# A change to a kernel

A Trainium2 kernel in raw Bass. Each change is traced through the code before it is run; then its result is given, and at the end why.

## The inputs

From the reference program:

~~~python
kernel_name = 'mk_macaron_d2_jaxref_r8_83d8ac'
~~~

The reference program's inputs, by name, type and shape:

~~~text
L0_attn_x: float32 [16, 512, 128]
L0_attn_Wq: float32 [128, 128]
L0_attn_bq: float32 [128]
L0_attn_Wk: float32 [128, 128]
L0_attn_bk: float32 [128]
L0_attn_Wv: float32 [128, 128]
L0_attn_bv: float32 [128]
L0_attn_Wo: float32 [128, 128]
L0_attn_bo: float32 [128]
L0_ffn_router_w: float32 [128, 8]
L0_ffn_w1: float32 [8, 128, 256]
L0_ffn_w3: float32 [8, 128, 256]
L0_ffn_w2: float32 [8, 256, 128]
L1_attn_ln_w: float32 [128]
L1_attn_ln_b: float32 [128]
L1_attn_W_qkv: float32 [128, 384]
L1_attn_b_qkv: float32 [384]
L1_attn_W_proj: float32 [128, 128]
L1_attn_b_proj: float32 [128]
L1_ffn_Wg: float32 [128, 8]
L1_ffn_bg: float32 [8]
L1_ffn_W1: float32 [8, 128, 512]
L1_ffn_b1: float32 [8, 512]
L1_ffn_W2: float32 [8, 512, 128]
L1_ffn_b2: float32 [8, 128]
~~~

## The kernel

This version passes the check below. Parts that the changes do not touch are left out, as marked.

~~~python
from contextlib import ExitStack
import concourse.bass as bass
from concourse import mybir
ALU = mybir.AluOpType
ACT = mybir.ActivationFunctionType
F32 = mybir.dt.float32
F16 = mybir.dt.float16
BF16 = mybir.dt.bfloat16
AX = mybir.AxisListType.X
P = 128
D = 128
T = 512
NS = T // P
NH = 16
DH = D // NH
NG = 4
HG = NH // NG
ST = P // HG
MROW = 3 * DH
E = 8
# ... lines 21 to 23 left out
HB = NB // 2
PADL = WIN
TP = NB * QB
TK = PADL + TP
WS = 64.0
LN_EPS = 1e-5
# ... lines 30 to 35 stand in the diff
CH = {"ffn0": 2, "ffn1": 4}
LEAD = {"ffn0": 3, "ffn1": 3}
def kind(n):
    return KIND[n // SLOTS]
def is_ffn(n):
    return kind(n).startswith("ffn")
FF = [n for n in range(MAINS) if is_ffn(n)]
AT = [n for n in range(MAINS) if not is_ffn(n)]
CBASE = [sum(E * CH[kind(m)] for m in FF if m < n) for n in range(MAINS + 1)]
LNBASE = [sum(2 if kind(m) == "full" else 1 for m in range(n)) for n in range(MAINS + 1)]
C0 = E * CH["ffn0"]
TILES = {"win": NB // HB, "full": NS}
# ... lines 48 to 54 stand in the diff
    BODIES = SEQS // SLOTS
    F0, F1 = w1.shape[2], W1.shape[2]
    assert x.shape[1:] == (T, D) and F0 == CH["ffn0"] * P and F1 == CH["ffn1"] * P and SEQS % SLOTS == 0
    nc.disable_value_cache = True
    ctx = ExitStack()
    with ctx:
        def sb(name, shape, dt=F32):
            return ctx.enter_context(nc.sbuf_tensor(name, shape, dt))
        def sem(name):
            return ctx.enter_context(nc.semaphore(name))
# ... lines 65 to 71 left out
        wo = sb("wo", [P, 2, 2, D], F16)
        wr = sb("wr", [P, 2, 2, E], F16)
        b2s = sb("b2s", [2 * E, 2, D], F16)
# ... lines 75 to 79 left out
        bob = sb("bob", [P, 2, D])
        bgb = sb("bgb", [P, E])
        lnwb = sb("lnwb", [P, D])
        lnbb = sb("lnbb", [P, D])
        tri = sb("tri", [P, E, E])
        ident = sb("ident", [P, P])
        ident16 = sb("ident16", [P, P], F16)
# ... lines 87 to 91 left out
        xw = sb("xw", [P, SLOTS, NS, D])
        xn = sb("xn", [P, SLOTS, NS, D])
        zz = sb("zz", [P, SLOTS, NS, D])
        xT = sb("xT", [P, SLOTS, 2, TK], F16)
        cT = sb("cT", [2 * E, SLOTS, T], F16)
# ... lines 97 to 102 left out
        ex = sb("ex", [P, NS, E])
        gt = sb("gt", [P, NS, E, E])
        eq = sb("eq", [P, NS, E, E])
        rank = sb("rank", [P, NS, E])
        cw = sb("cw", [P, NS, E])
        zs = sb("zs", [P, NS])
        ssum = sb("ssum", [P, NS])
        c2 = sb("c2", [P, NS, 2 * E], F16)
# ... lines 111 to 115 left out
        acc = sb("acc", [P, 2, T])
# ... lines 117 to 128 left out
        oT = sb("oT", [P, 2, TP])
        rec = sb("rec", [P, NS, HG])
        ao = sb("ao", [P, NS, NH, DH])
        aT = sb("aT", [P, 2, T], F16)
# ... lines 133 to 145 left out
        Y = ctx.enter_context(nc.psum_tensor("Y", [P, 2, T], F32))
        T0 = ctx.enter_context(nc.psum_tensor("T0", [P, T], F32))
        T1 = ctx.enter_context(nc.psum_tensor("T1", [P, T], F32))
        T0h = T0[:].bitcast(F16)
        T1h = T1[:].bitcast(F16)
# ... lines 151 to 156 left out
        NFF, NAT = len(FF), len(AT)
# ... lines 158 to 160 left out
        s_rstd = signal("rstd_ready", LNBASE[MAINS])
        s_xn = signal("norm_ready", MAINS)
        s_xt = signal("normT_in_psum", MAINS)
        s_xh = signal("normT_hi_ready", MAINS)
        s_xl = signal("normT_lo_ready", MAINS)
        s_lg = signal("logits_in_psum", NFF)
        s_ls = signal("logits_shifted", NFF)
        s_ex = signal("router_exp_ready", NFF)
        s_c2 = signal("combine_ready", NFF)
        s_cp = signal("combineT_in_psum", NFF)
        s_ct = signal("combineT_ready", NFF)
# ... lines 172 to 181 left out
        s_yc = signal("weighted_ready", NFF * E)
        s_ac = signal("accumulated", NFF * E)
        s_b2 = signal("bias2_in_psum", NFF // 2)
        s_b2c = signal("bias2_ready", NFF // 2)
        s_fin = signal("result_in_psum", MAINS)
        s_x = signal("residual_done", MAINS)
# ... lines 188 to 197 left out
        s_qm = signal("q_with_max_ready", NAT * NG)
# ... lines 199 to 201 left out
        s_o = signal("attn_outT_ready", NAT * NG)
        s_ot = signal("attn_out_in_psum", NAT * NG)
        s_ao = signal("attn_out_normed", NAT * NG)
        s_at = signal("attnT_in_psum", NAT)
        s_ah = signal("attnT_hi_ready", NAT)
        s_al = signal("attnT_lo_ready", NAT)
        s_dve = signal("vector_step", DVE_STEPS)
# ... lines 209 to 217 left out
        def count(it, s, n):
            return it * per_body[s.name] + max(n, 0) + 1
        def chunk(n, q):
            return CBASE[n] + q
        def fi(n):
            return FF.index(n)
        def ai(n):
            return AT.index(n)
        def glu(n, q):
            return fi(n) * C0 + q
        def plain(n, q):
            return (fi(n) - NFF // 2) * E * CH["ffn1"] + q
        def unit(n, g, u):
# ... lines 231 to 236 stand in the diff
            return xin[:, n % SLOTS] if n < SLOTS else xw[:, n % SLOTS]
        def flat(ap):
# ... lines 239 to 247 stand in the diff
        for k in range(F1 // F0):
            es = slice(k * E * F0 // F1, (k + 1) * E * F0 // F1)
            big.append((W1[es].rearrange("e h f -> h e f"), W1s, k * E * F0))
# ... lines 251 to 255 left out
        def _(sp):
# ... lines 257 to 267 left out
            for dst, src in little:
                sp.dma_start(dst, src).then_inc(s_ld, 16)
# ... lines 270 to 292 left out
        def _(pe):
            mm = nc.tensor.matmul
            def product(o, weights, moving, first=True, last=True, **kw):
                terms = [(0, 0), (1, 0), (0, 1)]
                for k, (i, j) in enumerate(terms):
                    ins = mm(o, weights(i), moving(j), start=first and k == 0, stop=last and k == 2, **kw)
                return ins
            def tokens(a, j):
                return xT[:, a, j, PADL:PADL + T]
            def turn(ps, src, width, ident_, at):
                return nc.tensor.transpose(ps[:, at:at + width], src, ident_)
# ... lines 304 to 309 left out
            mm(U[:, 2, 0:2 * D + E], ones[:], flat(rows[:, 4:7])[:, 0:2 * D + E], start=True, stop=True).then_inc(s_sp, 1)
# ... lines 311 to 314 left out
            for k in range(2):
                ins = mm(U[:, 3, 4 * NG + k:4 * NG + k + 1], lrow[:, k], ones[:, 0:1], start=True, stop=True)
            ins.then_inc(s_sp, 1)
            nc.tensor.transpose(Y[:, 0, 0:E * CH["ffn1"]], b1st[:], ident[0:E * CH["ffn1"], 0:E * CH["ffn1"]])\
# ... lines 319 to 338 stand in the diff
                        at = PADL + s * P
# ... lines 340 to 356 stand in the diff
                W = W1s if k == "ffn1" else w1s
                V = W2s if k == "ffn1" else w2s
                def cols(w, q):
                    return lambda i: w[:, i, q * P:(q + 1) * P]
                def gate(q):
                    if q >= 2:
                        pe.wait_ge(s_si, count(it, s_si, glu(n, q - 2) + 1))
                    product(U[:, 2 * (q % 2)], cols(w1s, q), lambda j: tokens(a, j)).then_inc(s_gt, 1)
                def up(q):
                    if k == "ffn0":
                        if q >= 2:
                            pe.wait_ge(s_pr, count(it, s_pr, glu(n, q - 2) + 1))
                        product(U[:, 2 * (q % 2) + 1], cols(w3s, q), lambda j: tokens(a, j)).then_inc(s_up, 1)
                    elif k == "ffn1":
# ... lines 371 to 413 stand in the diff
                    c = ((p % 2) * NG + p // 2) * P
                    product(U[:, bank(p)], lambda i_: wqk[:, l, i_, c:c + P], lambda j: tokens(a, j)).then_inc(s_pj, 1)
                for p in range(4):
                    project(p)
                for b in range(NS if full else NB):
                    at = PADL + b * P if full else b * QB
# ... lines 420 to 426 stand in the diff
                    pe.wait_ge(s_mx, count(it, s_mx, unit(n, g, u) - 1))
                    t, h = u // HG, g * HG + u % HG
                    if full:
                        ins = mm(U[:, u % 2], q3[:, g, t * P:(t + 1) * P], kz[:, h, PADL:PADL + T],
# ... lines 431 to 438 left out
                def scores(g, u):
                    pe.wait_ge(s_qm, count(it, s_qm, i * NG + g + 1))
# ... lines 441 to 452 left out
                def values(g, t):
                    pe.wait_ge(s_v, count(it, s_v, i + 1))
                    pe.wait_ge(s_pe, count(it, s_pe, unit(n, g, t * HG + HG)))
                    pe.wait_ge(s_o, count(it, s_o, i * NG + (g - 1 if full else g)))
                    ring = tile(n, g, t) % 2 * HG
                    for b in range(1 if full else HB):
                        for j in range(HG):
                            r, h = strip(j), g * HG + j
                            if full:
                                ins = mm(Y[r, g % 2], v4[:, t, h], pT[:, ring + j], start=t == 0,
                                         stop=t == NS - 1, tile_position=(0, ST * j))
                            else:
                                ins = mm(Y[r, t, b * QB:(b + 1) * QB], v4[:, t * HB + b, h],
                                         pT[:, ring + j, b * QB:(b + 1) * QB], start=True, stop=True,
# ... lines 467 to 472 stand in the diff
                        w = P if full else QB
                        ins = nc.tensor.transpose(T0h[:, b * w:(b + 1) * w], mp[0:w, g % 2, b], ident16[0:w, 0:w])
                    ins.then_inc(s_mt, 1)
                def turn_out(g):
                    pe.wait_ge(s_o, count(it, s_o, i * NG + g + 1))
                    pe.wait_ge(s_qm, count(it, s_qm, i * NG + min(g + 2, NG)))
                    pe.wait_ge(s_ao, count(it, s_ao, i * NG + g))
                    for s in range(NS):
                        ins = turn(T0, oT[:, g % 2, s * P:(s + 1) * P], P, ident[:], s * P)
                    ins.then_inc(s_ot, 1)
                for u in range(nu):
# ... lines 484 to 491 stand in the diff
                        if g + 1 < NG:
                            for_max(g + 1, u)
                        scores(g, u)
                        if u % HG == 1 and u > HG:
# ... lines 496 to 523 stand in the diff
            activate = nc.scalar.activation
            def copy(o, i, scale=1.0):
                return activate(o, i, ACT.Copy, scale=scale)
            for k, (_, dst, c) in enumerate(big):
                eng.wait_ge(s_big[k % 2], 16 * (k // 2 + 1))
                copy(dst[:, 0, c:c + E * F0], stage[:, k % 2], WS).then_inc(s_hs, 1)
# ... lines 530 to 544 stand in the diff
                def silu(q):
                    eng.wait_ge(s_gt, count(it, s_gt, glu(n, q) + 1))
                    eng.wait_ge(s_pr, count(it, s_pr, glu(n, q) - 3))
                    activate(act[:, q % 4], U[:, 2 * (q % 2)], ACT.Silu, scale=1 / WS).then_inc(s_si, 1)
                def spread(e):
                    eng.wait_ge(s_yc, count(it, s_yc, i * E + e - 1))
                    eng.wait_ge(s_cb, count(it, s_cb, i * E + e + 1))
                    copy(cbs[:, e % 2], T0[:]).then_inc(s_cs, 1)
# ... lines 553 to 555 left out
                for q in range(nch):
                    Q = chunk(n, q)
                    eng.wait_ge(s_dn, count(it, s_dn, Q - 3))
                    if k == "ffn0":
                        eng.wait_ge(s_pr, count(it, s_pr, glu(n, q) + 1))
# ... lines 561 to 567 stand in the diff
                        bias = b1c[:, q:q + 1]
# ... lines 569 to 582 stand in the diff
                full = k == "full"
                nu = UNITS[k]
                w = T if full else HB * QB
                def out(g):
                    eng.wait_ge(s_pv, count(it, s_pv, tile(n, g, nu // HG)))
                    eng.wait_ge(s_ot, count(it, s_ot, i * NG + g - 1))
                    if full:
                        copy(oT[:, g % 2, 0:T], Y[:, g % 2]).then_inc(s_o, 1)
                    else:
                        copy(oT[:, g % 2].rearrange("p (a b) -> p a b", a=2), Y[:, :, 0:w]).then_inc(s_o, 1)
                def biased(p):
                    eng.wait_ge(s_pj, count(it, s_pj, i * 2 * NG + p + 1))
                    eng.wait_ge(s_qk, count(it, s_qk, i * 2 * NG + p - 1))
                    c = (p % 2) * NG + p // 2
                    bias = qkb[:, l, c:c + 1]
                    activate(qk32[:, p % 2], U[:, bank(p)], ACT.Identity, bias=bias, scale=1 / WS)
# ... lines 599 to 608 stand in the diff
                        eng.wait_ge(s_sc, count(it, s_sc, unit(n, g, u) + 1))
                        eng.wait_ge(s_pv, count(it, s_pv, tile(n, g, t) - 1))
                        activate(pT[:, tile(n, g, t) % 2 * HG + j, 0:w], U[:, 2 + u % 2, 0:w], ACT.Exp, scale=SCALE)\
# ... lines 612 to 625 stand in the diff
        @block.gpsimd
        def _(pool):
            g = nc.gpsimd
            done = [0]
            def step(ins):
                done[0] += 1
                ins.then_inc(s_sg, 1)
                pool.wait_ge(s_sg, done[0])
# ... lines 634 to 667 left out
            step(g.memset(v4[:, :, :, DH:DH + 1], 1.0))
            step(g.memset(mp[:], 0.0))
            for s in loop_sems + [s_out]:
                pool.sem_inc(s, 1)
            pool.sem_inc(s_go, 1)
# ... lines 673 to 680 stand in the diff
                i, C = fi(n), CH[kind(n)]
                def accumulate(e):
                    if e == 0:
                        pool.wait_ge(s_fin, count(it, s_fin, n - 1))
                        if kind(n) == "ffn1":
                            pool.wait_ge(s_b2c, count(it, s_b2c, i - NFF // 2 + 1))
                    pool.wait_ge(s_yc, count(it, s_yc, i * E + e + 1))
                    if e == 0 and kind(n) == "ffn0":
                        g.tensor_tensor(acc[:, n % 2], zero[:], yc[:, e % 2], ALU.add).then_inc(s_ac, 1)
# ... lines 690 to 696 stand in the diff
                        pool.wait_ge(s_hi, count(it, s_hi, glu(n, q) + 1))
# ... lines 698 to 715 stand in the diff
            done = [0]
            def link(ins):
# ... lines 718 to 740 left out
            for l in range(2):
                src = smallT if l == 0 else small[:, 1]
# ... lines 743 to 761 left out
            link(vec.tensor_copy(b1c[:], Y[:, 0, 0:E * CH["ffn1"]]))
            for k, (_, dst, c) in enumerate(big):
                v.wait_ge(s_hs, k + 1)
                vec.scalar_tensor_tensor(dst[:, 1, c:c + E * F0], stage[:, k % 2], WS, dst[:, 0, c:c + E * F0],
                                         ALU.mult, ALU.subtract).then_inc(s_los, 1)
            v.wait_ge(s_los, len(big))
            v.sem_inc(s_go, 1)
            v.wait_ge(s_go, SETUP_DONE)
            steps = [0]
# ... lines 771 to 786 stand in the diff
                    step(ins)
                    vec.tensor_scalar(ve[:], mv[:, :, 1], LN_EPS, None, ALU.add).then_inc(s_var, 1)
                def normalise(dst, src):
                    for s in range(NS):
# ... lines 791 to 827 stand in the diff
                        step(vec.tensor_scalar(lg[:], logits, 1 / WS, None, ALU.mult))
                    else:
                        step(vec.scalar_tensor_tensor(lg[:], logits, 1 / WS, bcast(bgb[:], NS, 1), ALU.mult,
# ... lines 831 to 845 stand in the diff
                    step(vec.reciprocal(ssum[:], ssum[:]))
# ... lines 847 to 855 stand in the diff
                def weigh(e):
                    v.wait_ge(s_dn, count(it, s_dn, chunk(n, (e + 1) * C)))
                    v.wait_ge(s_cs, count(it, s_cs, i * E + e + 1))
                    v.wait_ge(s_ac, count(it, s_ac, i * E + e - 1))
                    vec.tensor_tensor(yc[:, e % 2], Y[:, e % 2], cbs[:, e % 2], ALU.mult).then_inc(s_yc, 1)
                def spread(e):
                    v.wait_ge(s_cb, count(it, s_cb, i * E + e + 1))
                    vec.tensor_copy(cbs[:, e % 2], T0[:]).then_inc(s_cs, 1)
                for q in range(nch):
                    Q = chunk(n, q)
                    if k == "ffn0":
                        v.wait_ge(s_si, count(it, s_si, glu(n, q) + 1))
                        v.wait_ge(s_up, count(it, s_up, Q + 1))
                        v.wait_ge(s_lo, count(it, s_lo, Q - 3))
                        vec.scalar_tensor_tensor(gated[:, Q % 4], U[:, 2 * (q % 2) + 1], 1 / WS, act[:, q % 4],
# ... lines 871 to 891 stand in the diff
                full = k == "full"
                nu = UNITS[k]
                nb, w, width = (NS, P, T) if full else (NB, QB, TP)
                def strips(p):
                    v.wait_ge(s_pb, count(it, s_pb, i * 2 * NG + p + 1))
                    g, hi_, exact, mask = p // 2, qk16[:, p % 2], qk32[:, p % 2], lom[:, p % 2:p % 2 + 1]
                    if p % 2 == 0:
                        vec.scalar_tensor_tensor(q3[:, g, 0:T], hi_, mask, exact, ALU.mult, ALU.add).then_inc(s_qk, 1)
                        return
                    vec.scalar_tensor_tensor(k3[:, g % 2], hi_, mask, exact, ALU.mult, ALU.add).then_inc(s_kt, 1)
# ... lines 902 to 909 left out
                for b in range(nb):
                    src = Y[:, 0, b * P:(b + 1) * P] if full else Y[:, b // HB, (b % HB) * P:(b % HB + 1) * P]
# ... lines 912 to 918 stand in the diff
                    if full:
                        vec.tensor_reduce(mxs[:, g % 2, j, t:t + 1], U[:, u % 2], AX, ALU.max).then_inc(s_mx, 1)
                    else:
                        vec.tensor_reduce(mxs[0:QB, g % 2, j, t * HB:(t + 1) * HB],
                                          U[0:QB, u % 2, 0:HB * P].rearrange("p (b k) -> p b k", k=P), AX,
                                          ALU.max).then_inc(s_mx, 1)
                def negate(g):
                    v.wait_ge(s_mx, count(it, s_mx, unit(n, g, nu)))
                    dst = mp[0:w, g % 2, 0:nb].rearrange("p b (j r) -> p b j r", r=ST)[:, :, :, MROW]
                    vec.tensor_scalar(dst, mxs[0:w, g % 2, :, 0:nb].rearrange("p j b -> p b j"), -1.0, None,
                                      ALU.mult).then_inc(s_mp, 1)
                def with_max(g):
# ... lines 931 to 986 stand in the diff
        'L1_attn_ln_w', 'L1_attn_ln_b', 'L1_attn_W_qkv', 'L1_attn_b_qkv', 'L1_attn_W_proj',
        'L1_attn_b_proj', 'L1_ffn_Wg', 'L1_ffn_bg', 'L1_ffn_W1', 'L1_ffn_b1', 'L1_ffn_W2', 'L1_ffn_b2']
# ... lines 989 to 1004 left out
~~~

## The check

Each version is built for the chip and then run in the instruction-level simulator with its race detector on. The run must end, and the outputs must be finite and agree with the reference within bounds. A version can fail by a data race, a semaphore race, a deadlock, NaN or inf, wrong values, a read of memory that it has not written, or a refusal by the build. The simulator fills memory that was never written with NaN and refuses most reads of bytes that still belong to an earlier tile. The race detector takes semaphore waits and drains, with what follows from them, as order. Queue order serves between TensorE's matmuls and transposes, except in the row-tile case below; on another engine it does not order a compute instruction's write after an earlier compute instruction's read, whatever the distance. It also counts as data races, when nothing orders them, two engines on one PSUM bank and 32-partition quadrant, reads included; two matmuls from different row tiles of one tiling mode into one bank and quadrant; and two Pool instructions in which different Q7 cores both read or both write the same 16 partitions, the cores being counted from each operand's start partition. A wait on an engine's compute instruction covers its earlier compute instructions. Most reads of SBUF or PSUM bytes last written under another tensor's name are refused, padding included.

## Change 1, to the kernel above

~~~diff
--- before.py
+++ after.py
@@ -30,6 +30,7 @@
 NEG = -1e30
 SCALE = DH ** -0.5
 SLOTS = 2
+POS = 16
 STAGES = 6
 MAINS = STAGES * SLOTS
 KIND = ["ffn0", "win", "ffn0", "ffn1", "full", "ffn1"]
@@ -48,7 +49,7 @@
 UNITS = {k: HG * t for k, t in TILES.items()}
 UBASE = [sum(NG * UNITS[kind(m)] for m in AT if m < n) for n in range(MAINS + 1)]
 LITTLE = 22
-DVE_STEPS = 152
+DVE_STEPS = 168
 def build(nc, x, Wq, bq, Wk, bk, Wv, bv, Wo, bo, rw0, w1, w3, w2, lnw, lnb, Wqkv, bqkv, Wproj, bproj,
           Wg, bg, W1, b1, W2, b2, out):
     SEQS = x.shape[0]
@@ -231,6 +232,11 @@
             return UBASE[n] + g * UNITS[kind(n)] + u
         def tile(n, g, t):
             return UBASE[n] // HG + g * TILES[kind(n)] + t
+        def ends(n, q):
+            per = E * CH[kind(n)] // POS
+            return q // per if q % per == per - 1 else None
+        def within(n, g, u):
+            return {UNITS[kind(n)] // 4: 3 + 3 * g, UNITS[kind(n)] * 3 // 4 - 1: 4 + 3 * g}.get(u)
         def bank(p):
             return p if p < 4 else 2 + p % 2
         def xres(n):
@@ -239,9 +245,6 @@
             return ap.rearrange("p a b -> p (a b)")
         def strip(j):
             return slice(ST * j, ST * (j + 1))
-        def walk(n, body):
-            return {("v",): 0, ("first",): 1, (0, "mid"): 2, (0, "end"): 3, (1, "mid"): 4, (1, "end"): 5,
-                    (2, "end"): 6, (3, "end"): 7}.get(body)
         block = ctx.enter_context(nc.Block())
         big = [(w1.rearrange("e h f -> h e f"), w1s, 0), (w3.rearrange("e h f -> h e f"), w3s, 0),
                (w2.rearrange("e (c f) d -> f (e c) d", f=P), w2s, 0)]
@@ -319,20 +322,42 @@
               .then_inc(s_sp, 1)
             pe.wait_ge(s_go, SETUP_DONE)
             def hook(it, n, pos):
-                m = n + 1
-                if pos == 0 and n >= 1 and is_ffn(n - 1):
-                    pe.wait_ge(s_ac, count(it, s_ac, (fi(n - 1) + 1) * E))
+                b, m = n - 1, n + 1
+                if b >= 0 and is_ffn(b) and pos == 1:
+                    pe.wait_ge(s_ac, count(it, s_ac, (fi(b) + 1) * E))
+                    if n < MAINS and is_ffn(n):
+                        pe.wait_ge(s_ct, count(it, s_ct, fi(n) + 1))
                     for s in range(NS):
-                        ins = turn(T1, acc[:, (n - 1) % 2, s * P:(s + 1) * P], P, ident[:], s * P)
+                        ins = turn(T1, acc[:, b % 2, s * P:(s + 1) * P], P, ident[:], s * P)
                     ins.then_inc(s_fin, 1)
+                if b >= 0 and not is_ffn(b):
+                    i, l = ai(b), 0 if kind(b) == "win" else 1
+                    if pos == 0:
+                        pe.wait_ge(s_o, count(it, s_o, (i + 1) * NG))
+                        if is_ffn(n):
+                            pe.wait_ge(s_ct, count(it, s_ct, fi(n) + 1))
+                        for s in range(NS):
+                            ins = turn(T1, oT[:, (NG - 1) % 2, s * P:(s + 1) * P], P, ident[:], s * P)
+                        ins.then_inc(s_ot, 1)
+                    if pos == 2:
+                        pe.wait_ge(s_ao, count(it, s_ao, (i + 1) * NG))
+                        for s in range(NS):
+                            ins = turn(T1, flat(ao[:, s]), P, ident[:], s * P)
+                        ins.then_inc(s_at, 1)
+                    if pos == 4:
+                        pe.wait_ge(s_al, count(it, s_al, i + 1))
+                        for s in range(NS):
+                            ins = product(T1[:, s * P:(s + 1) * P], lambda i_: aT[:, i_, s * P:(s + 1) * P],
+                                          lambda j: wo[:, l, j])
+                        ins.then_inc(s_fin, 1)
                 if m >= MAINS:
                     return
-                if pos == 3:
+                if pos == 9:
                     pe.wait_ge(s_xn, count(it, s_xn, m + 1))
                     for s in range(NS):
                         ins = turn(T1, xn[:, m % 2, s], P, ident[:], s * P)
                     ins.then_inc(s_xt, 1)
-                if pos == 5 and is_ffn(m):
+                if pos == 11 and is_ffn(m):
                     pe.wait_ge(s_xl, count(it, s_xl, m + 1))
                     r = 0 if kind(m) == "ffn0" else 1
                     for s in range(NS):
@@ -340,17 +365,17 @@
                         ins = product(T1[:, s * E:(s + 1) * E], lambda i: xT[:, m % 2, i, at:at + P],
                                       lambda j: wr[:, r, j])
                     ins.then_inc(s_lg, 1)
-                if pos == 7 and is_ffn(m):
-                    pe.wait_ge(s_c2, count(it, s_c2, fi(m) + 1))
-                    for s in range(NS):
-                        ins = nc.tensor.transpose(T1h[0:2 * E, s * P:(s + 1) * P], c2[:, s], ident16[:])
-                    ins.then_inc(s_cp, 1)
-            def prior_read(it, n):
+            def y_read(it, n):
                 if n and is_ffn(n - 1):
                     pe.wait_ge(s_yc, count(it, s_yc, (fi(n - 1) + 1) * E))
+                elif n:
+                    pe.wait_ge(s_o, count(it, s_o, (ai(n - 1) + 1) * NG))
+            def t0_read(it, n):
+                if n and is_ffn(n - 1):
                     pe.wait_ge(s_cs, count(it, s_cs, (fi(n - 1) + 1) * E))
                 elif n:
-                    pe.wait_ge(s_x, count(it, s_x, n))
+                    pe.wait_ge(s_qm, count(it, s_qm, (ai(n - 1) + 1) * NG))
+                    pe.wait_ge(s_ao, count(it, s_ao, (ai(n - 1) + 1) * NG - 1))
             def ffn(it, n):
                 a, k = n % 2, kind(n)
                 C, L, nch = CH[k], LEAD[k], E * CH[k]
@@ -371,43 +396,56 @@
                         if q >= 4:
                             pe.wait_ge(s_lo, count(it, s_lo, chunk(n, q - 4) + 1))
                         product(U[:, q % 4], cols(W, q), lambda j: tokens(a, j)).then_inc(s_up, 1)
+                def combine():
+                    pe.wait_ge(s_c2, count(it, s_c2, fi(n) + 1))
+                    for s in range(NS):
+                        ins = nc.tensor.transpose(T1h[0:2 * E, s * P:(s + 1) * P], c2[:, s], ident16[:])
+                    ins.then_inc(s_cp, 1)
                 def broadcast(e):
                     if e:
                         pe.wait_ge(s_cs, count(it, s_cs, fi(n) * E + e))
                     elif k == "ffn1":
-                        mm(T0[:], b2s[:, 0], cT[:, a], start=True, stop=False)
-                        mm(T0[:], b2s[:, 1], cT[:, a], start=False, stop=True).then_inc(s_b2, 1)
                         pe.wait_ge(s_b2c, count(it, s_b2c, fi(n) - NFF // 2 + 1))
+                    else:
+                        pe.wait_ge(s_ct, count(it, s_ct, fi(n) + 1))
+                        t0_read(it, n)
                     mm(T0[:], sel[:, e], cT[:, a], start=True, stop=True).then_inc(s_cb, 1)
-                pe.wait_ge(s_ct, count(it, s_ct, fi(n) + 1))
+                pe.wait_ge(s_xl, count(it, s_xl, n + 1))
                 for q in range(L):
                     if k == "ffn0":
                         gate(q)
                     up(q)
-                prior_read(it, n)
+                    if q == 1:
+                        combine()
+                y_read(it, n)
                 for q in range(nch):
                     e = q // C
                     if k == "ffn0" and q + L < nch:
                         gate(q + L)
                     if q + L < nch:
                         up(q + L)
-                    if q % C == 0:
+                    if k == "ffn1" and q == 1:
+                        pe.wait_ge(s_ct, count(it, s_ct, fi(n) + 1))
+                        t0_read(it, n)
+                        mm(T0[:], b2s[:, 0], cT[:, a], start=True, stop=False)
+                        mm(T0[:], b2s[:, 1], cT[:, a], start=False, stop=True).then_inc(s_b2, 1)
+                    if q % C == C - 1:
                         broadcast(e)
-                        if e >= 2:
-                            pe.wait_ge(s_yc, count(it, s_yc, fi(n) * E + e - 1))
+                    if q % C == 0 and e >= 2:
+                        pe.wait_ge(s_yc, count(it, s_yc, fi(n) * E + e - 1))
                     pe.wait_ge(s_lo, count(it, s_lo, chunk(n, q) + 1))
                     Q = chunk(n, q)
                     product(Y[:, e % 2], cols(V, q), lambda j: (lo if j else hi)[:, Q % 4],
                             first=q % C == 0, last=q % C == C - 1).then_inc(s_dn, 1)
-                    if q % C == C - 1:
-                        hook(it, n, e)
+                    if ends(n, q) is not None:
+                        hook(it, n, ends(n, q))
             def attention(it, n):
                 a, k, i = n % 2, kind(n), ai(n)
                 l = 0 if k == "win" else 1
                 full = k == "full"
                 nu = UNITS[k]
                 pe.wait_ge(s_xl, count(it, s_xl, n + 1))
-                prior_read(it, n)
+                y_read(it, n)
                 def project(p):
                     if p >= 4:
                         pe.wait_ge(s_pb, count(it, s_pb, i * 2 * NG + p - 1))
@@ -420,7 +458,7 @@
                     o = Y[:, 0, b * P:(b + 1) * P] if full else Y[:, b // HB, (b % HB) * P:(b % HB + 1) * P]
                     ins = product(o, lambda i_: xT[:, a, i_, at:at + P], lambda j: wv[:, l, j])
                 ins.then_inc(s_vp, 1)
-                hook(it, n, walk(n, ("v",)))
+                hook(it, n, 0)
                 pe.wait_ge(s_pb, count(it, s_pb, i * 2 * NG + 2))
                 def for_max(g, u):
                     pe.wait_ge(s_qk, count(it, s_qk, i * 2 * NG + 2 * g + 2))
@@ -467,6 +505,8 @@
                                          tile_position=(0, ST * j))
                     ins.then_inc(s_pv, 1)
                 def turn_max(g):
+                    if g == 0:
+                        t0_read(it, n)
                     pe.wait_ge(s_mp, count(it, s_mp, i * NG + g + 1))
                     pe.wait_ge(s_ao, count(it, s_ao, i * NG + g - 1))
                     for b in range(NS if full else NB):
@@ -484,8 +524,10 @@
                     for_max(0, u)
                     if u % 2 and u < 8:
                         project(4 + u // 2)
+                    if u == nu // 2 - 1:
+                        hook(it, n, 1)
                 turn_max(0)
-                hook(it, n, walk(n, ("first",)))
+                hook(it, n, 2)
                 pe.wait_ge(s_pb, count(it, s_pb, (i + 1) * 2 * NG))
                 for g in range(NG):
                     for u in range(nu):
@@ -496,28 +538,19 @@
                             values(g, u // HG - 1)
                         if u == nu // 2 and g:
                             turn_out(g - 1)
-                        if u == nu // 2 - 1:
-                            hook(it, n, walk(n, (g, "mid")))
+                        if within(n, g, u) is not None:
+                            hook(it, n, within(n, g, u))
                     values(g, nu // HG - 1)
                     if g + 1 < NG:
                         turn_max(g + 1)
-                    hook(it, n, walk(n, (g, "end")))
-                turn_out(NG - 1)
-                pe.wait_ge(s_ao, count(it, s_ao, (i + 1) * NG))
-                for s in range(NS):
-                    ins = turn(T0, flat(ao[:, s]), P, ident[:], s * P)
-                ins.then_inc(s_at, 1)
-                pe.wait_ge(s_al, count(it, s_al, i + 1))
-                for s in range(NS):
-                    ins = product(Y[:, 0, s * P:(s + 1) * P], lambda i_: aT[:, i_, s * P:(s + 1) * P],
-                                  lambda j: wo[:, l, j])
-                ins.then_inc(s_fin, 1)
+                    hook(it, n, 5 + 3 * g)
+                hook(it, n, POS - 1)
             with pe.Fori(0, BODIES) as it:
-                for pos in range(E):
+                for pos in range(POS):
                     hook(it, -1, pos)
                 for n in range(MAINS):
                     (ffn if is_ffn(n) else attention)(it, n)
-                hook(it, MAINS, 0)
+                hook(it, MAINS, 1)
                 pe.wait_ge(s_x, count(it, s_x, MAINS))
         @block.scalar
         def _(eng):
@@ -530,15 +563,18 @@
             eng.sem_inc(s_go, 1)
             eng.wait_ge(s_go, SETUP_DONE)
             def hook(it, n, pos):
-                m = n + 1
+                b, m = n - 1, n + 1
+                if b >= 0 and not is_ffn(b) and pos == 3:
+                    eng.wait_ge(s_at, count(it, s_at, ai(b) + 1))
+                    copy(aT[:, 0], T1[:]).then_inc(s_ah, 1)
                 if m >= MAINS:
                     return
-                if pos == 4:
+                if pos == 10:
                     eng.wait_ge(s_xt, count(it, s_xt, m + 1))
                     copy(xT[:, m % 2, 0, PADL:PADL + T], T1[:]).then_inc(s_xh, 1)
-                if pos == 6 and is_ffn(m):
+                if pos == 13 and is_ffn(m):
                     eng.wait_ge(s_ls, count(it, s_ls, fi(m) + 1))
-                    activate(flat(ex[:]), flat(cw[:]), ACT.Exp).then_inc(s_ex, 1)
+                    activate(flat(ex[:]), flat(cw[:]), ACT.Tanh, scale=0.5).then_inc(s_ex, 1)
             def ffn(it, n):
                 k, i = kind(n), fi(n)
                 C, L, nch = CH[k], LEAD[k], E * CH[k]
@@ -561,7 +597,7 @@
                         copy(hi[:, Q % 4], gated[:, Q % 4]).then_inc(s_hi, 1)
                         if q + L < nch:
                             silu(q + L)
-                        if q % C == 0:
+                        if q % C == C - 1:
                             spread(q // C)
                     else:
                         eng.wait_ge(s_up, count(it, s_up, Q + 1))
@@ -569,14 +605,13 @@
                         activate(hi[:, Q % 4], U[:, q % 4], ACT.Gelu_apprx_tanh, bias=bias, scale=1 / WS)
                         activate(U[:, q % 4], U[:, q % 4], ACT.Gelu_apprx_tanh, bias=bias, scale=1 / WS)\
                             .then_inc(s_hf, 1)
-                        if q == L:
+                        if q == 1 + L:
                             eng.wait_ge(s_ac, count(it, s_ac, i * E))
                             eng.wait_ge(s_fin, count(it, s_fin, n - 1))
                             eng.wait_ge(s_b2, count(it, s_b2, i - NFF // 2 + 1))
                             copy(acc[:, n % 2], T0[:]).then_inc(s_b2c, 1)
-                    if q % C == 0 and q:
-                        hook(it, n, q // C - 1)
-                hook(it, n, E - 1)
+                    if ends(n, q) is not None:
+                        hook(it, n, ends(n, q))
             def attention(it, n):
                 k, i = kind(n), ai(n)
                 l = 0 if k == "win" else 1
@@ -599,10 +634,12 @@
                     activate(qk16[:, p % 2], U[:, bank(p)], ACT.Identity, bias=bias, scale=1 / WS).then_inc(s_pb, 1)
                 for p in range(4):
                     biased(p)
-                hook(it, n, walk(n, ("v",)))
+                hook(it, n, 0)
                 for p in range(4, 2 * NG):
                     biased(p)
-                hook(it, n, walk(n, ("first",)))
+                    if p == 5:
+                        hook(it, n, 1)
+                hook(it, n, 2)
                 for g in range(NG):
                     for u in range(nu):
                         t, j = u // HG, u % HG
@@ -612,14 +649,13 @@
                             .then_inc(s_pe, 1)
                         if u == 1 and g:
                             out(g - 1)
-                        if u == nu // 2 - 1:
-                            hook(it, n, walk(n, (g, "mid")))
-                    hook(it, n, walk(n, (g, "end")))
+                        if within(n, g, u) is not None:
+                            hook(it, n, within(n, g, u))
+                    hook(it, n, 5 + 3 * g)
+                hook(it, n, POS - 1)
                 out(NG - 1)
-                eng.wait_ge(s_at, count(it, s_at, i + 1))
-                copy(aT[:, 0], T0[:]).then_inc(s_ah, 1)
             with eng.Fori(0, BODIES) as it:
-                for pos in range(E):
+                for pos in range(POS):
                     hook(it, -1, pos)
                 for n in range(MAINS):
                     (ffn if is_ffn(n) else attention)(it, n)
@@ -673,8 +709,8 @@
             pool.wait_ge(s_go, SETUP_DONE)
             def hook(it, n, pos):
                 m = n + 1
-                if m < MAINS and pos == 1:
-                    for k in range(LNBASE[m], LNBASE[m + 1]):
+                if m < MAINS and (pos == 6 or pos == 8 and kind(m) == "full"):
+                    for k in [LNBASE[m] + (pos == 8)]:
                         pool.wait_ge(s_var, count(it, s_var, k + 1))
                         g.tensor_tensor(rstd[:], ve[:], mhalf[:], ALU.pow).then_inc(s_rstd, 1)
             def ffn(it, n):
@@ -690,7 +726,6 @@
                     else:
                         pool.wait_ge(s_ac, count(it, s_ac, i * E + e))
                         g.tensor_tensor(acc[:, n % 2], acc[:, n % 2], yc[:, e % 2], ALU.add).then_inc(s_ac, 1)
-                    hook(it, n, e)
                 if kind(n) == "ffn0":
                     for q in range(E * C):
                         Q = chunk(n, q)
@@ -698,18 +733,21 @@
                         g.tensor_tensor(lo[:, Q % 4], gated[:, Q % 4], hi[:, Q % 4], ALU.subtract).then_inc(s_lo, 1)
                         if q >= 2 * C + 1 and (q - 1) % C == 0:
                             accumulate((q - 1) // C - 2)
+                        hook(it, n, ends(n, q))
                     accumulate(E - 2)
                     accumulate(E - 1)
                 else:
                     for e in range(E):
                         accumulate(e)
+                        hook(it, n, 2 * e + 2)
             with pool.Fori(0, BODIES) as it:
-                hook(it, -1, 1)
+                hook(it, -1, 6)
                 for n in range(MAINS):
                     if is_ffn(n):
                         ffn(it, n)
                     else:
-                        hook(it, n, 1)
+                        hook(it, n, 6)
+                        hook(it, n, 8)
         @block.vector
         def _(v):
             vec = nc.vector
@@ -771,16 +809,24 @@
             def bcast(ap, n_, axis=2):
                 shape = list(ap.shape)
                 return ap.unsqueeze(axis).broadcast_to(shape[:axis] + [n_] + shape[axis:])
+            def normed(it, ps, g):
+                o = ps[:].rearrange("p (s j r) -> p s j r", j=HG, r=ST)
+                steps[0] += 1
+                vec.reciprocal(rec[:], o[:, :, :, DH]).then_inc(s_dve, 1)
+                v.wait_ge(s_dve, count(it, s_dve, steps[0]))
+                vec.tensor_tensor(ao[:, :, g * HG:(g + 1) * HG], o[:, :, :, 0:DH], bcast(rec[:], DH, 3),
+                                  ALU.mult).then_inc(s_ao, 1)
             def hook(it, n, pos):
                 m = n + 1
                 def step(ins):
                     steps[0] += 1
                     ins.then_inc(s_dve, 1)
                     v.wait_ge(s_dve, count(it, s_dve, steps[0]))
-                def moments(src):
-                    for s in range(NS):
+                def statistics(src, tiles):
+                    for s in tiles:
                         ins = vec.bn_stats(st6[:, s], src[:, s])
-                    step(ins)
+                    return ins
+                def moments():
                     vec.memset(ve[:], 0.0)
                     for s in range(NS):
                         ins = vec.bn_aggr(mv[:, s], st6[:, s])
@@ -791,37 +837,60 @@
                         ins = vec.tensor_scalar(dst[:, s], src[:, s], mv[:, s, 0:1], rstd[:, s:s + 1],
                                                 ALU.subtract, ALU.mult)
                     return ins
-                if pos == 1 and n >= 1 and is_ffn(n - 1):
-                    b = n - 1
+                b = n - 1
+                if b >= 0 and is_ffn(b) and pos == 2:
                     v.wait_ge(s_fin, count(it, s_fin, b + 1))
                     if b < SLOTS:
                         v.wait_ge(s_out, it * 16 * SLOTS + 1)
                     vec.scalar_tensor_tensor(flat(xw[:, b % 2]), T1[:], 0.5 / WS, flat(xres(b)), ALU.mult,
                                              ALU.add).then_inc(s_x, 1)
-                    v.wait_ge(s_x, count(it, s_x, b + 1))
+                if b >= 0 and not is_ffn(b):
+                    i, l, res = ai(b), 0 if kind(b) == "win" else 1, xw[:, b % 2]
+                    if pos == 1:
+                        v.wait_ge(s_ot, count(it, s_ot, (i + 1) * NG))
+                        normed(it, T1, NG - 1)
+                    if pos == 3:
+                        v.wait_ge(s_ah, count(it, s_ah, i + 1))
+                        vec.tensor_tensor(aT[:, 1], T1[:], aT[:, 0], ALU.subtract).then_inc(s_al, 1)
+                        step(vec.tensor_tensor(res, res, bcast(bob[:, l], NS, 1), ALU.add))
+                    if pos == 4 and kind(b) == "full":
+                        step(vec.tensor_tensor(flat(res), flat(res), flat(zz[:, b % 2]), ALU.add))
+                    if pos == 5:
+                        v.wait_ge(s_fin, count(it, s_fin, b + 1))
+                        vec.scalar_tensor_tensor(flat(res), T1[:], 1 / WS, flat(res), ALU.mult,
+                                                 ALU.add).then_inc(s_x, 1)
                 if m >= MAINS:
                     return
                 a = m % 2
-                if pos == 1:
+                if pos == 5:
+                    if b >= 0:
+                        v.wait_ge(s_x, count(it, s_x, b + 1))
                     if m < SLOTS:
                         v.wait_ge(s_xin[a], it * 16 + 16)
-                    moments(xres(m))
-                if pos == 2:
+                    statistics(xres(m), range(NS // 2))
+                if pos == 6:
+                    step(statistics(xres(m), range(NS // 2, NS)))
+                    moments()
+                if pos == 8:
                     v.wait_ge(s_rstd, count(it, s_rstd, LNBASE[m] + 1))
                     if kind(m) != "full":
                         normalise(xn[:, a], xres(m)).then_inc(s_xn, 1)
                     else:
                         step(normalise(zz[:, a], xres(m)))
-                        moments(zz[:, a])
-                        v.wait_ge(s_rstd, count(it, s_rstd, LNBASE[m] + 2))
-                        step(normalise(xn[:, a], zz[:, a]))
-                        step(vec.tensor_tensor(xn[:, a], xn[:, a], bcast(lnwb[:], NS, 1), ALU.mult))
-                        vec.tensor_tensor(xn[:, a], xn[:, a], bcast(lnbb[:], NS, 1), ALU.add).then_inc(s_xn, 1)
-                if pos == 4:
+                        step(statistics(zz[:, a], range(NS)))
+                        moments()
+                if pos == 9 and kind(m) == "full":
+                    v.wait_ge(s_rstd, count(it, s_rstd, LNBASE[m] + 2))
+                    step(normalise(xn[:, a], zz[:, a]))
+                    step(vec.tensor_tensor(xn[:, a], xn[:, a], bcast(lnwb[:], NS, 1), ALU.mult))
+                    vec.tensor_tensor(xn[:, a], xn[:, a], bcast(lnbb[:], NS, 1), ALU.add).then_inc(s_xn, 1)
+                if pos == 11:
                     v.wait_ge(s_xh, count(it, s_xh, m + 1))
                     vec.tensor_tensor(xT[:, a, 1, PADL:PADL + T], T1[:], xT[:, a, 0, PADL:PADL + T],
                                       ALU.subtract).then_inc(s_xl, 1)
-                if pos == 6 and is_ffn(m):
+                if not is_ffn(m):
+                    return
+                if pos == 12:
                     v.wait_ge(s_lg, count(it, s_lg, fi(m) + 1))
                     logits = T1[:, 0:NS * E].rearrange("p (s e) -> p s e", e=E)
                     if kind(m) == "ffn0":
@@ -831,15 +900,21 @@
                                                       ALU.add))
                     step(vec.tensor_reduce(mx[:], lg[:], AX, ALU.max))
                     vec.tensor_tensor(cw[:], lg[:], bcast(mx[:], E), ALU.subtract).then_inc(s_ls, 1)
+                if pos == 13:
                     other, own = bcast(lg[:], E, 2), bcast(lg[:], E, 3)
                     vec.tensor_tensor(gt[:], other, own, ALU.is_gt)
                     step(vec.tensor_tensor(eq[:], other, own, ALU.is_equal))
                     step(vec.tensor_tensor(eq[:], eq[:], bcast(tri[:], NS, 1), ALU.mult))
                     step(vec.tensor_tensor(gt[:], gt[:], eq[:], ALU.add))
-                    step(vec.tensor_reduce(rank[:], gt[:], AX, ALU.add))
+                    vec.tensor_reduce(rank[:], gt[:], AX, ALU.add)
+                if pos == 14:
                     v.wait_ge(s_ex, count(it, s_ex, fi(m) + 1))
+                    step(vec.tensor_scalar(cw[:], ex[:], -1.0, 1.0, ALU.mult, ALU.add))
+                    step(vec.reciprocal(cw[:], cw[:]))
+                    step(vec.scalar_tensor_tensor(flat(ex[:]), flat(ex[:]), 1.0, flat(cw[:]), ALU.add, ALU.mult))
                     step(vec.scalar_tensor_tensor(flat(cw[:]), flat(rank[:]), 1.5, flat(ex[:]), ALU.is_lt, ALU.mult))
                     step(vec.tensor_reduce(ssum[:], cw[:], AX, ALU.add))
+                if pos == 15:
                     if kind(m) == "ffn1":
                         step(vec.tensor_reduce(zs[:], ex[:], AX, ALU.add))
                         step(vec.scalar_tensor_tensor(ssum[:], zs[:], 1e-8, ssum[:], ALU.mult, ALU.add))
@@ -847,9 +922,6 @@
                     step(vec.tensor_tensor(cw[:], cw[:], bcast(ssum[:], E), ALU.mult))
                     step(vec.tensor_copy(c2[:, :, 0:E], cw[:]))
                     vec.tensor_tensor(c2[:, :, E:2 * E], cw[:], c2[:, :, 0:E], ALU.subtract).then_inc(s_c2, 1)
-                if pos == E and is_ffn(m):
-                    v.wait_ge(s_cp, count(it, s_cp, fi(m) + 1))
-                    vec.tensor_copy(cT[:, a], T1h[0:2 * E, 0:T]).then_inc(s_ct, 1)
             def ffn(it, n):
                 k, i = kind(n), fi(n)
                 C, L, nch = CH[k], LEAD[k], E * CH[k]
@@ -871,21 +943,21 @@
                                                  ALU.mult, ALU.mult).then_inc(s_pr, 1)
                         if q >= C + L and (q - L) % C == 0:
                             weigh((q - L) // C - 1)
-                            hook(it, n, (q - L) // C - 1)
                     else:
                         v.wait_ge(s_hf, count(it, s_hf, plain(n, q) + 1))
                         vec.tensor_tensor(lo[:, Q % 4], U[:, q % 4], hi[:, Q % 4], ALU.subtract).then_inc(s_lo, 1)
-                        if q % C == 0:
-                            if q:
-                                weigh(q // C - 1)
-                                hook(it, n, q // C - 1)
+                        if q % C == C - 1:
                             spread(q // C)
+                        if q % C == 0 and q:
+                            weigh(q // C - 1)
+                    if q == 0:
+                        v.wait_ge(s_cp, count(it, s_cp, i + 1))
+                        vec.tensor_copy(cT[:, n % 2], T1h[0:2 * E, 0:T]).then_inc(s_ct, 1)
+                    if ends(n, q) is not None:
+                        hook(it, n, ends(n, q))
                 if k == "ffn0":
                     weigh(E - 2)
-                    hook(it, n, E - 2)
                 weigh(E - 1)
-                hook(it, n, E - 1)
-                hook(it, n, E)
             def attention(it, n):
                 k, i = kind(n), ai(n)
                 l = 0 if k == "win" else 1
@@ -912,7 +984,7 @@
                     ins = vec.scalar_tensor_tensor(v4[:, b, :, 0:DH], src.rearrange("p (h d) -> p h d", d=DH), 1 / WS,
                                                    bvb[:, l].rearrange("p (h d) -> p h d", d=DH), ALU.mult, ALU.add)
                 ins.then_inc(s_v, 1)
-                hook(it, n, walk(n, ("v",)))
+                hook(it, n, 0)
                 def maxima(g, u):
                     v.wait_ge(s_sa, count(it, s_sa, unit(n, g, u) + 1))
                     t, j = u // HG, u % HG
@@ -931,56 +1003,37 @@
                     v.wait_ge(s_mt, count(it, s_mt, i * NG + g + 1))
                     vec.tensor_tensor(q3m[:, g % 2, 0:width], T0h[:, 0:width], q3[:, g, 0:width], ALU.add)\
                         .then_inc(s_qm, 1)
-                def normed(g):
-                    v.wait_ge(s_ot, count(it, s_ot, i * NG + g + 1))
-                    o = T0[:].rearrange("p (s j r) -> p s j r", j=HG, r=ST)
-                    steps[0] += 1
-                    vec.reciprocal(rec[:], o[:, :, :, DH]).then_inc(s_dve, 1)
-                    v.wait_ge(s_dve, count(it, s_dve, steps[0]))
-                    vec.tensor_tensor(ao[:, :, g * HG:(g + 1) * HG], o[:, :, :, 0:DH], bcast(rec[:], DH, 3),
-                                      ALU.mult).then_inc(s_ao, 1)
                 for u in range(nu):
                     maxima(0, u)
                     if u % 2 and 3 <= u <= 9:
                         strips(4 + u // 2 - 1)
+                    if u == nu // 2 - 1:
+                        hook(it, n, 1)
                 if nu <= 9:
                     strips(2 * NG - 1)
                 negate(0)
                 with_max(0)
-                hook(it, n, walk(n, ("first",)))
+                hook(it, n, 2)
                 for g in range(NG):
                     for u in range(nu):
                         if g + 1 < NG:
                             maxima(g + 1, u)
-                        if u == nu // 2 - 1:
-                            hook(it, n, walk(n, (g, "mid")))
+                        if within(n, g, u) is not None:
+                            hook(it, n, within(n, g, u))
                     if g:
-                        normed(g - 1)
+                        v.wait_ge(s_ot, count(it, s_ot, i * NG + g))
+                        normed(it, T0, g - 1)
                     if g + 1 < NG:
                         negate(g + 1)
                         with_max(g + 1)
-                    hook(it, n, walk(n, (g, "end")))
-                normed(NG - 1)
-                v.wait_ge(s_ah, count(it, s_ah, i + 1))
-                vec.tensor_tensor(aT[:, 1], T0[:], aT[:, 0], ALU.subtract).then_inc(s_al, 1)
-                if full:
-                    steps[0] += 1
-                    vec.tensor_tensor(flat(xw[:, n % 2]), flat(xw[:, n % 2]), flat(zz[:, n % 2]), ALU.add)\
-                        .then_inc(s_dve, 1)
-                    v.wait_ge(s_dve, count(it, s_dve, steps[0]))
-                steps[0] += 1
-                vec.tensor_tensor(xw[:, n % 2], xw[:, n % 2], bcast(bob[:, l], NS, 1), ALU.add).then_inc(s_dve, 1)
-                v.wait_ge(s_dve, count(it, s_dve, steps[0]))
-                v.wait_ge(s_fin, count(it, s_fin, n + 1))
-                vec.scalar_tensor_tensor(flat(xw[:, n % 2]), Y[:, 0], 1 / WS, flat(xw[:, n % 2]), ALU.mult,
-                                         ALU.add).then_inc(s_x, 1)
-                hook(it, n, E)
+                    hook(it, n, 5 + 3 * g)
+                hook(it, n, POS - 1)
             with v.Fori(0, BODIES) as it:
-                for pos in range(E + 1):
+                for pos in range(POS):
                     hook(it, -1, pos)
                 for n in range(MAINS):
                     (ffn if is_ffn(n) else attention)(it, n)
-                hook(it, MAINS, 1)
+                hook(it, MAINS, 2)
             assert steps[0] == DVE_STEPS, steps[0]
 _INS = ['L0_attn_x', 'L0_attn_Wq', 'L0_attn_bq', 'L0_attn_Wk', 'L0_attn_bk', 'L0_attn_Wv', 'L0_attn_bv',
         'L0_attn_Wo', 'L0_attn_bo', 'L0_ffn_router_w', 'L0_ffn_w1', 'L0_ffn_w3', 'L0_ffn_w2',
~~~

### Trace

1. Hunks in order.
   - Constants: `POS = 16`, `DVE_STEPS` 152 to 168.
   - Helpers: `ends` and `within` replace `walk`.
   - TensorE hook: finishes b = n-1 (acc turn, oT turn, ao turn, Wo product, all in T1) and prepares m = n+1. `prior_read` splits into `y_read` and `t0_read`.
   - TensorE `ffn`: starts on s_xl, `combine` moves in, and `broadcast(e)` moves to the last chunk of e.
   - TensorE attention: hooks at new places, tail removed.
   - ScalarE: aT copy at pos 3, xT copy at pos 10, Tanh for Exp at pos 13. `spread` moves to `q % C == C - 1`, the bias copy to q = 1+L.
   - Pool: rstd at pos 6 and 8.
   - VectorE: `normed` with a bank argument, tail of attention moved to pos 1, 3, 4, 5, preparation over pos 5 to 15, cT copy at q = 0 of `ffn`.

2. Step count. Each m takes 2 steps at pos 6: 24. Each full m takes 3 at pos 8 and 2 at pos 9: 10. Each attention has 4 `normed` and the bob add, plus zz for the two full ones: 22. Router: ffn0 2+3+5+3 = 13, ffn1 15, four of each: 112. The sum is 168, so the assertion holds.

3. Is Tanh a correct substitute? t = tanh(x/2), `cw = 1 - t`, reciprocal, then `(ex + 1) * cw` gives (1+t)/(1-t) = exp(x). With x <= 0 the denominator lies in [1, 2], so nothing is infinite, and the cancellation error is small in absolute terms. `rank` is issued without its own step, but the waits of the next steps cover it before its read.

4. Is U free when `ffn` starts on s_xl alone? The last down product of a previous ffn waited on s_lo, which follows the last readers of U. For ffn0, Pool waits s_hi, ScalarE waits s_pr and VectorE waits s_si. After attention, `values` waited on s_pe and `turn_max(3)` on s_mp, behind all maxima. This closes.

5. T1 reuse. `combine` waits s_c2, behind the logits read. The acc and oT turns in an ffn wait s_ct, behind the cT copy. The ao turn waits s_ao, behind `normed`. The Wo product waits s_al, behind both aT reads. The xn turn waits s_xn, behind the residual read. ScalarE and VectorE reads of T1 are chained by s_ah and s_xh. No bank conflict appears.

6. T0 and Y reuse. After attention, `t0_read` waits s_qm and s_ao for three normed groups, which are exactly the T0 ones. `y_read` waits for all four `out` copies. After ffn the waits are s_cs and s_yc. These close.

7. Slots and `ends`. FF = 0, 1, 4, 5, 6, 7, 10, 11; attention is 2, 3, 8, 9. For ffn0, per = 8*2/16 = 1, so hook pos = q. For ffn1, per = 2, so pos p falls at q = 2p+1. An ffn following attention is n = 4 (ffn0, b = 3) or n = 10 (ffn1, b = 9).

8. Take n = 4, with C = 2, L = 3, fi = 2. Does each engine reach hook pos 3 without needing what another holds behind it?
   - VectorE at q = 3 writes product 3 (s_pr), does no `weigh` (q < 5), then enters hook(4, 3). Since b = 3 is attention it executes `v.wait_ge(s_ah, count(it, s_ah, i + 1))` with i = 1, so two signals are needed. The first came from hook(3, 3) on ScalarE.
   - The second comes only from ScalarE's hook(4, 3): `copy(aT[:, 0], T1[:]).then_inc(s_ah, 1)`.
   - ScalarE reaches it at the end of its q = 3. Before it stand the hi copy, `silu(6)` and, since 3 % 2 == 1, `spread(1)`.
   - `spread(1)` waits `s_cb` for i*E + 2 signals, so it needs `broadcast(1)`.

9. Where does TensorE issue `broadcast(1)`? In its trip q = 3, under `if q % C == C - 1`. Earlier in that trip come `gate(6)` and `up(6)`. `gate(6)` waits for silu 4, issued by ScalarE at q = 1, and passes. `silu(6)` on ScalarE is therefore satisfied too.
   - `up(6)` executes `pe.wait_ge(s_pr, count(it, s_pr, glu(n, q - 2) + 1))` with q = 6: glu(4, 4) + 1 = 32 + 5 = 37 signals, so VectorE's product 4 must be done. The bank U[1] held up(4), so the wait is a genuine need.
   - VectorE issues product 4 in its trip q = 4, after hook(4, 3) has returned.

10. Does the initial increment alter that? `count` adds 1 for the set-up increment made by Pool, so it needs exactly 37 real signals. Tiles 0 and 1 give 32, and trips 0 to 3 of n = 4 give 36. The wait is one short.

11. The cycle: VectorE waits s_ah; ScalarE stands in `spread(1)` on s_cb; TensorE stands in `up(6)` on s_pr; product 4 is behind VectorE's wait. Could another source break it? `broadcast` has one call site, `spread` for ffn0 is only on ScalarE, and the aT copy is only in the ScalarE hook. The left-out ScalarE lines 553 to 555 stand before the q loop, where the silu prologue would be; the diff shows the loop's order directly. Waits on an in-order queue hold later instructions, so nothing overtakes.

12. Did earlier tiles pass the same spot? For n = 0 and 1, b is -1 or an ffn, so pos 3 does nothing on either engine. For n = 3 (attention inside attention) ScalarE's pos 3 stands at g = 0, u = 2, after TensorE's pos 2, and needs no `spread`. So execution gets to n = 4 and stops there.

13. The other ordered exchanges in ffn0, for comparison. ScalarE's pos 10 is even, so no `spread` precedes it at q = 10; its `silu(13)` needs gate(13), which needs only silu 11. Pos 11 on VectorE then closes. At pos 13 ScalarE has `spread(6)`, but VectorE waits for s_ex only at pos 14, with product 14 already issued; `up(15)` needs product 13, so `broadcast(6)` can be reached. These two are sound, unlike pos 3.

14. n = 10 with b = 9. ScalarE's pos 3 comes at q = 7, where ffn1 has no ScalarE `spread`; VectorE does `spread(1)` before its own hook, and TensorE's `up(10)` at q = 7 needs only lo 6. The bias exchange closes too: `broadcast(0)` at q = 3 needs ScalarE's q = 4, which needs up(4) from TensorE's q = 1. The fault is confined to n = 4.

15. Weighing: no race or illegal operand was found ahead of n = 4, and the cycle of steps 8 to 11 depends on no timing. The forecast is a hang in the first body, at n = 4, chunk 3, with TensorE, ScalarE and VectorE waiting on each other and Pool waiting for s_hi behind them.

Verdict before the run: it deadlocks (chance of passing: 3 in 100).

### Result

The version deadlocked.

~~~text
DeadlockException: Deadlock detected!
simulate(): machine quiescent with 15 timeline(s) still parked — deadlock:
  Core 0: PE waits for DVE, DVE waits for ACT, ACT waits for PE.
  The program has branches, so an instruction said to be still to come may never run.
  Core 0: PE is stuck at I-4083 (Matmult, kernel.py:301): gated_ready (Sem118) is 37 and must be >= 38. DVE I-19313 (TensorScalarPtr, kernel.py:942) adds 1 on each pass of its loop, and DVE is stuck in that loop at I-21307; 63 more instructions would add to it.
  Core 0: DVE is stuck at I-21307 (TensorTensor, kernel.py:854): attnT_hi_ready (Sem149) is 2 and
~~~

## Trying a fix

Steps 8 to 11 found this cycle. PE's gated_ready 37 is the set-up 1 plus 36 products; 38 needs product 4. DVE's attnT_hi_ready 2 is 1 plus one copy; its bound is cut off. ACT's own line is cut off too. The repair must put ScalarE's second copy before `spread(1)`.

~~~diff
--- before.py
+++ after.py
@@ -598,6 +598,4 @@
                         if q + L < nch:
                             silu(q + L)
-                        if q % C == C - 1:
-                            spread(q // C)
                     else:
                         eng.wait_ge(s_up, count(it, s_up, Q + 1))
@@ -613,4 +611,6 @@
                     if ends(n, q) is not None:
                         hook(it, n, ends(n, q))
+                    if k == "ffn0" and q % C == C - 1:
+                        spread(q // C)
             def attention(it, n):
                 k, i = kind(n), ai(n)
~~~

The copy at position 3 needs only `s_at` from TensorE's trip 2, whose `up(5)` needs product 3, already issued. It frees product 4, `up(6)` and `broadcast(1)`. At position 13, Tanh needs only VectorE's position 12, which needs no `spread(6)`. No count or buffer changes. The main risk is a race or wrong value beyond n = 4 that the deadlock hid, especially around left-out lines. Chance of passing: 83 in 100.

The patched version passed the check.

The pass confirms that no deadlock, race or wrong value remained behind the first stop in the simulator; the patched version was not run on a chip. The patch cures the cycle and keeps the change. It gives up the earlier place of `spread` in the odd ffn0 trips. At position 13 Tanh now precedes `spread(6)`, which step 13 had found sound the other way round. No run tested that part alone. The word "must" before the patch was too strong: by the printed code, `broadcast(1)` issued before `up(6)`, or the VectorE wait on `s_ah` placed after product 4, would also open this cycle; neither was run.

## Why change 1 failed

The deciding rule comes from the code: a wait holds everything later on its queue, so a signal must not stand behind a wait that needs, directly or through a third engine, work that another engine has behind its own wait for that signal. In the kernel before change 1 the aT copy stood in the attention tail on ScalarE, outside the next tile's chunk loop, so no `spread` of that tile came before it. A chip would hang too (not run), since the Trainium skill's page on debugging hangs lists unsatisfiable semaphore waits as a cause.

The trace in hindsight. Steps 8 to 11 decided it, and they hold. Step 10 counts real signals; the set-up increment makes up its difference from the message. Step 11 placed the silu prologue in left-out lines, a guess on which the cycle does not rest. The result settles that step 12's earlier tiles got through. The pass of the patched version agrees with steps 13 and 14 finding no other cycle, and with the checks of steps 2 to 6.

To carry over. When work of one tile is moved into hooks inside the next tile's chunk loop, write out each engine's order within one trip and check that a signal another engine waits for does not stand behind a wait that needs, directly or through a third engine, work that comes after that engine's wait, such as its next chunk.
